# A change to a kernel

A Trainium2 kernel in raw Bass. Each change is traced through the code before it is run; then its result is given, and at the end why.

## The inputs

The reference program's inputs, by name, type and shape:

~~~text
x: float32 [2, 1024, 256]
ctx_1024: float32 [2, 154, 256]
fside_BxSxS2_0: float32 [2, 1024, 154]
mask_BxSxS2_ik1: int32 [2, 1024, 154]
g_xattn: float32 [4]
g_ffn: float32 [4]
L0_xattn_projection: float32 [64, 256]
L0_ffn_shared_w1: float32 [1024, 256]
L0_ffn_shared_w2: float32 [256, 1024]
L0_ffn_experts_w1: float32 [8, 1024, 256]
L0_ffn_experts_w2: float32 [8, 256, 1024]
L0_ffn_gate_w: float32 [8, 256]
L1_xattn_wq_k: float32 [256, 256]
L1_xattn_wq_b: float32 [256]
L1_xattn_wk_k: float32 [256, 256]
L1_xattn_wk_b: float32 [256]
L1_xattn_wv_k: float32 [256, 256]
L1_xattn_wv_b: float32 [256]
L1_xattn_wo_k: float32 [256, 256]
L1_xattn_wo_b: float32 [256]
L1_ffn_Wg: float32 [8, 256]
L1_ffn_W1: float32 [8, 512, 256]
L1_ffn_W2: float32 [8, 512, 256]
L1_ffn_W3: float32 [8, 256, 512]
L2_xattn_w_sim: float32 [768]
L2_xattn_b_sim: float32 [1]
L2_xattn_W_qv: float32 [1024, 256]
L2_xattn_b_qv: float32 [256]
L2_ffn_norm_weight: float32 [256]
L2_ffn_router_w: float32 [8, 256]
L2_ffn_sw1: float32 [256, 1024]
L2_ffn_sb1: float32 [1024]
L2_ffn_sw2: float32 [1024, 256]
L2_ffn_sb2: float32 [256]
L2_ffn_ew1: float32 [8, 256, 1024]
L2_ffn_eb1: float32 [8, 1024]
L2_ffn_ew2: float32 [8, 1024, 256]
L2_ffn_eb2: float32 [8, 256]
L3_xattn_W: float32 [256, 512]
L3_xattn_b: float32 [256]
L3_ffn_router_w: float32 [256, 8]
L3_ffn_router_b: float32 [8]
L3_ffn_sw1: float32 [256, 512]
L3_ffn_sb1: float32 [512]
L3_ffn_sw2: float32 [512, 256]
L3_ffn_sb2: float32 [256]
L3_ffn_rw1: float32 [8, 256, 512]
L3_ffn_rb1: float32 [8, 512]
L3_ffn_rw2: float32 [8, 512, 256]
L3_ffn_rb2: float32 [8, 256]
~~~

## The kernel

This version passes the check below. Parts that the changes do not touch are left out, as marked.

~~~python
from contextlib import ExitStack
import numpy as np
import concourse.bass as bass
from concourse import mybir
from concourse.alu_op_type import AluOpType as ALU
F32 = mybir.dt.float32
I32 = mybir.dt.int32
U32 = mybir.dt.uint32
ACT = mybir.ActivationFunctionType
AX = mybir.AxisListType
P = 128
D = 256
# ... lines 13 to 16 left out
NT = T // P
# ... lines 18 to 37 left out
def kernel_body(nc, a, out, xn_tokens, xn_rows, y_rows):
    with ExitStack() as ctx:
# ... lines 40 to 46 left out
        W = sb("W", [P, max(WSLOTS[l] * WSIZE[l] for l in range(LAYERS))])
        arena = sb("arena", [P, 4 * 1024])
        misc = sb("misc", [P, 2560])
        xn = sb("xn", [P, 2, D])
        xT = sb("xT", [P, 2, DK, P])
# ... lines 52 to 117 left out
        XNs = W[:, w_end:w_end + NT * D].rearrange("p (i n) -> p i n", i=NT)
# ... lines 119 to 137 left out
        TWO, ONE = [ps[5], ps[0]], [ps[5], ps[5]]
# ... lines 139 to 142 left out
        xn_ready, t_done, xT_ready = sem("xn_ready"), sem("t_done"), sem("xT_ready")
        xn_copied = sem("xn_copied")
        x_done = sem("x_done")
        set_pe, set_act, set_v, set_pool = sem("set_pe"), sem("set_act"), sem("set_v"), sem("set_pool")
        r_done, rf_ready, o_done = sem("r_done"), sem("rf_ready"), sem("o_done")
# ... lines 148 to 156 left out
        xn_stored, lg_done, lg_used = sems("xn_stored"), sem("lg_done"), sem("lg_used")
# ... lines 158 to 170 left out
        def wait(eng, s, value):
            if type(value) is int and value <= 0:
                return
            eng.wait_ge(s, value)
# ... lines 175 to 197 left out
        def token_tiles(eng, steps, body):
            def pair(q, b, end=False):
                for u in range(2):
                    body(2 * q + u, u, q, b, 0 if not end else (1 if u == 0 else 2))
            before = steps.count if steps else 0
            pair(0, 0)
            probe[0] = steps.count - before if steps else 0
            loop(eng, steps, 1, NTB // 2, lambda q: pair(q, 0))
            loop(eng, steps, NTB // 2, NT // 2 - 1, lambda q: pair(q, 1))
            pair(NT // 2 - 1, 1, True)
# ... lines 208 to 216 left out
        def expert_tiles(eng, steps, n, body, at=None, between=None):
# ... lines 218 to 235 left out
        FX = [0, 32, 64, 112]
        FX2 = 80
        FG = [16, 48, 96, 128]
# ... lines 239 to 243 left out
        def _(sp):
# ... lines 245 to 261 left out
            for l in range(LAYERS):
                def store_xn(i, u, q, b, last):
                    wait(sp, xn_ready, FG[l] + i + 1)
                    sp.dma_start(xn_tokens[bass.ds(i * P, P), :], xn[:, u, :]).then_inc(xn_stored[u], 16)
# ... lines 266 to 272 left out
                if SHARED[l]:
                    token_tiles(sp, None, store_xn)
# ... lines 275 to 314 left out
            token_tiles(sp, None, store_out)
            sp.wait_ge(out_stored, 16 * NT)
        @block.gpsimd
        def _(pool):
# ... lines 319 to 350 left out
            for l in range(LAYERS):
                if l == 1:
# ... lines 353 to 378 left out
                    def body(i, u, q, b, last):
                        if not last:
                            load(i + 2, u, q + 1)
                        if last < 2:
                            weigh(i + 1, 1 - u, q + u, [0])
                        if not last:
                            mask(i + 2, u, q + 1)
                        if last < 2:
                            weigh(i + 1, 1 - u, q + u, [1])
                    token_tiles(pool, None, body)
# ... lines 389 to 398 left out
                def scatter(i, u, q, b, last):
                    k = l // 2
                    wait(pool, sc_out[u], 32 * (NTB * k + q))
                    pool.dma_start(xn[:, u, :], xn_tokens[bass.ds(i * P, P), :]).then_inc(sc_in[u], 16)
# ... lines 403 to 405 left out
                    for k in range(TOPK):
                        pool.indirect_dma_start(xn_rows[:, :], bass.IndirectOffsetOnAxis(ap=idx[:, u, k, :], axis=0),
                                                xn[:, u, :], None).then_inc(sc_out[u], 16)
                if l % 2 == 0:
                    for u in range(2):
                        pool.wait_ge(xn_stored[u], 16 * NTB * sum(SHARED[:l + 1]))
                    token_tiles(pool, st, scatter)
                else:
                    pool.wait_ge(xn_copied, (l + 1) // 2 * NT + (NT if l == 3 else 0))
                    for i in range(NT):
                        for k in range(TOPK):
                            pool.indirect_dma_start(xn_rows[:, :],
                                                    bass.IndirectOffsetOnAxis(ap=pos[:, i, k:k + 1].bitcast(U32), axis=0),
                                                    XNs[:, i, :], None).then_inc(sc_all, 16)
# ... lines 420 to 439 left out
        def _(pe):
            def transpose_x(f, u, banks=TWO):
                wait(pe, xn_ready, f + 1)
                wait(pe, xT_ready, f - 1 if banks is TWO else f)
                for k in range(DK):
                    m = pe.transpose(banks[u][:, k * P:(k + 1) * P], xn[:, u, k * P:(k + 1) * P], ident[:, :])
                m.then_inc(t_done, 1)
            pe.wait_ge(consts, 12)
            pe.wait_ge(ctx_in, 16 * 9)
            for l in range(LAYERS):
                f0 = FX[l]
                if l == 0:
# ... lines 452 to 465 left out
                    def features(i, u):
                        wait(pe, xT_ready, f0 + i + 1)
                        wait(pe, rf_ready, i)
                        for k in range(DK):
                            m = pe.matmul(ps[2][0:M, 0:P], projT[:, k, :], xT[:, u, k, :],
# ... lines 471 to 475 left out
                    def body(i, u, q, b, last):
                        wait(pe, rf_ready, i + 1)
                        wait(pe, x_done, i - 1)
                        pe.matmul(ps[1 + 2 * u][:, 0:D + 1], rf[:, u, :], KVZ[:, b, :], start=True,
                                  stop=True).then_inc(o_done, 1)
                        if not last:
                            transpose_x(f0 + i + 2, u)
                        if last < 2:
                            features(i + 1, 1 - u)
                    token_tiles(pe, None, body)
                if l == 1:
# ... lines 487 to 503 left out
                    def queries(i, u):
                        wait(pe, xT_ready, f0 + i + 1)
                        wait(pe, q_ready, i)
                        for c in range(DK):
                            for k in range(DK):
                                m = pe.matmul(ps[1][:, c * P:(c + 1) * P], qkvo[:, 0, k, c * P:(c + 1) * P],
                                              xT[:, u, k, :], start=(k == 0), stop=(k == DK - 1))
# ... lines 511 to 553 left out
                    def project(i, u):
# ... lines 555 to 558 left out
                        m.then_inc(o_done, 1)
# ... lines 560 to 565 left out
                    def body(i, u, q, b, last, f0=f0):
                        first = type(i) is int and i == 0
                        if last < 2:
                            scores(i + 1, 1 - u, (i + 1) // NTB, 0)
                        if not last:
                            wait(pe, ot_ready, i - 1)
                            transpose_x(f0 + i + 2, u, ONE)
                        turn(i, u, 0)
                        turn(i, u, 1)
                        if last < 2:
                            scores(i + 1, 1 - u, (i + 1) // NTB, 1)
                        if not last:
                            wait(pe, x_done, NT + i - 1)
                            queries(i + 2, u)
                        product(i, b, 0)
                        product(i, b, 1)
                        if not first:
                            wait(pe, xT_ready, f0 + i + 3 if not last else f0 + NT)
                            turn_out(i - 1, 1 - u)
                        turn(i, u, 2)
                        turn(i, u, 3)
                        product(i, b, 2)
                        if not first:
                            wait(pe, q_ready, i + 3 if not last else NT)
                            project(i - 1, 1 - u)
                        turn(i, u, 4)
                        product(i, b, 3)
                        product(i, b, 4)
                    token_tiles(pe, None, body)
# ... lines 595 to 597 left out
                if l == 2:
# ... lines 599 to 605 left out
                    def similarity(i, u, b, n, used):
                        wait(pe, xT_ready, n + 1)
                        wait(pe, *used)
                        for k in range(DK):
                            pe.matmul(ps[2 - u][:, 0:S2], xT[:, u, k, :], CW[:, k, b, :], start=(k == 0), stop=False)
# ... lines 611 to 613 left out
                    def body(i, u, q, b, last, f0=f0):
                        similarity(i, u, b, f0 + i, (mx_ready, i - 1))
                        if not last:
                            transpose_x(f0 + i + 2, u)
                    token_tiles(pe, None, body)
                    pe.wait_ge(set_act, 4)
                    pe.wait_ge(xn_copied, 2 * NT)
# ... lines 621 to 644 left out
                    def project_x(i, u, b):
                        wait(pe, x_done, 2 * NT + i - 1)
                        for k in range(DK):
                            m = pe.matmul(ps[7 - u][:, 0:D], xT[:, u, k, :], hcW[:, b, k, :], start=(k == 0), stop=False)
                        m.then_inc(xpart_done, 1)
                    def project(i, u):
# ... lines 651 to 656 left out
                        m.then_inc(o_done, 1)
# ... lines 658 to 660 left out
                    def body(i, u, q, b, last, f1=f1):
                        turn(i, u)
                        project_x(i, u, b)
                        mix(i, u, b)
                        if last < 2:
                            similarity(i + 1, 1 - u, (i + 1) // NTB, f1 + i + 1, (a_ready, i))
                        if not last:
                            transpose_x(f1 + i + 2, u)
                        project(i, u)
                    token_tiles(pe, None, body)
                if l == 3:
# ... lines 672 to 680 left out
                    def body(i, u, q, b, last, f0=f0):
                        wait(pe, xT_ready, f0 + i + 1)
                        wait(pe, x_done, 3 * NT + i - 1)
                        for k in range(DK):
                            pe.matmul(ps[1 + 2 * u][:, 0:D], xT[:, u, k, :], W3x[:, 0, k, :], start=(k == 0), stop=False)
                        pe.matmul(ps[1 + 2 * u][:, 0:D], ones[0:1, :], rowB[0:1, b, :], start=False,
                                  stop=True).then_inc(o_done, 1)
                        if not last:
                            transpose_x(f0 + i + 2, u)
                    token_tiles(pe, None, body)
                g0 = FG[l]
                transpose_x(g0, 0)
                transpose_x(g0 + 1, 1)
                def body(i, u, q, b, last, g0=g0, l=l):
                    wait(pe, xT_ready, g0 + i + 1)
                    wait(pe, lg_used, l * NT + i - 1)
                    for k in range(DK):
                        m = pe.matmul(ps[6 - 2 * u][:, 0:E], xT[:, u, k, :], gateT[:, l, k, :], start=(k == 0), stop=(k == DK - 1))
                    m.then_inc(lg_done, 1)
                    if not last:
                        transpose_x(g0 + i + 2, u)
                token_tiles(pe, None, body)
                pe.wait_ge(rt_v, 2 * l + 2)
                cnt = Rt[:, 0:(NT + 1) * E]
                pe.matmul(ps[7][:, 0:(NT + 1) * E], ones[:, :], Rt[:, 136:136 + (NT + 1) * E], start=True, stop=False)
                pe.matmul(ps[7][:, 0:(NT + 1) * E], upper[:, :], cnt, start=False, stop=True).then_inc(rt_pe, 1)
                n, e0, up, hid = ETILES[l], EB0[l], UP[l], HID[l]
                nb, nh = up // 512, hid // P
                if SHARED[l]:
                    pe.wait_ge(w_shared, 16 * sum(SHARED[:l + 1]))
                def take(i, u, q):
                    wait(pe, xs_in[u], 16 * (EP[l][u] + q + 1))
                    wait(pe, exT_ready, e0 + i)
                    for k in range(DK):
                        m = pe.transpose(ps[5][:, k * P:(k + 1) * P], xs[:, u, k * P:(k + 1) * P], ident[:, :])
                    m.then_inc(et_done, 1)
                def upward(i, u):
                    wait(pe, exT_ready, e0 + i + 1)
                    wait(pe, w1_ready, e0 + i + 1)
                    wait(pe, hT_ready, e0 + i - 1)
                    for c in range(up // P):
                        for k in range(DK):
                            m = pe.matmul(ps[2 * u + c // 4][:, c % 4 * P:(c % 4 + 1) * P],
                                          w1[l % 2][u][:, k * up + c * P:k * up + (c + 1) * P],
                                          xT[:, u, k, :], start=(k == 0), stop=(k == DK - 1))
                    m.then_inc(u_done, 1)
                def downward(i, u):
                    at = i if SHARED[l] else i + NT
                    e = pe.value_load(etab[0:1, bass.ds(at, 1)], min_val=0, max_val=WSLOTS[l] - 1)
                    wait(pe, hT_ready, e0 + i + 1)
                    wait(pe, y_ready, e0 + i - 1)
                    for c in range(nh):
                        m = pe.matmul(ps[4 + 2 * u][:, 0:D], hT[:, u, c * P:(c + 1) * P],
                                      W[:, bass.ds(e * WSIZE[l] + (DK * up + c * D), D)],
                                      start=(c == 0), stop=(c == nh - 1))
                    m.then_inc(d_done, 1)
                take(0, 0, 0)
                take(1, 1, 0)
                upward(0, 0)
                take(2, 0, 1)
                def body(i, u, q, left):
                    if left > 0:
                        upward(i + 1, 1 - u)
                    if left > 2:
                        take(i + 3, 1 - u, q + 1 + u)
                    downward(i, u)
                expert_tiles(pe, None, n, body)
        @block.scalar
        def _(act):
# ... lines 750 to 755 stand in the diff
            nstd = 0
            for l in range(LAYERS):
                if l == 1:
                    act.wait_ge(set_pe, 3)
                    for c in range(DK):
                        m = act.activation(kT[:, c, :], ps[c][:, 0:B * S2], ACT.Identity, bias=bqk[:, 1, c:c + 1])
                    m.then_inc(set_act, 1)
                std(2 * l)
                if l == 0:
                    act.wait_ge(set_pe, 1)
                    act.activation(rfk[:, :, :, :].rearrange("p s b m -> p b s m"),
                                   ps[0][0:KH, 0:4 * M].rearrange("p (b s m) -> p b s m", b=B, s=2),
                                   ACT.Exp, scale=1.0 / 16.0).then_inc(set_act, 1)
                    def expo(i, u):
                        wait(act, r_done, i + 1)
                        wait(act, o_done, i - 1)
                        act.activation(rf[:, u, :], ps[2][0:M, 0:P], ACT.Exp, scale=1.0 / 16.0).then_inc(rf_ready, 1)
                    expo(0, 0)
                    def body(i, u, q, b, last):
                        if last < 2:
                            expo(i + 1, 1 - u)
                    token_tiles(act, None, body)
                if l == 1:
                    def queries(i, u):
                        wait(act, q_done, i + 1)
                        wait(act, s_done, 6 * (i - 1))
                        for c in range(DK):
                            m = act.activation(qT[:, u, c, :], ps[1][:, c * P:(c + 1) * P], ACT.Identity,
                                               bias=bqk[:, 0, c:c + 1])
                        m.then_inc(q_ready, 1)
                    def expo(i, u, c):
                        wait(act, mx1, 2 * i + c + 1)
                        for j in range(HC):
                            hh = c * HC + j
                            m = act.activation(PR[:, u, hh, :], PR[:, u, hh, :], ACT.Exp, bias=negm[:, u, hh:hh + 1],
                                               accum_out=rs[:, u, hh:hh + 1])
                        m.then_inc(e_ready, 1)
                    def copy(i, g):
                        wait(act, pt_done, 5 * i + g + 1)
                        wait(act, pv_done, 5 * i)
                        act.activation(PT[:, g, :], ps[0][:, :], ACT.Copy).then_inc(pt_a, 1)
                    queries(0, 0)
                    expo(0, 0, 0)
                    expo(0, 0, 1)
                    queries(1, 1)
                    def body(i, u, q, b, last):
                        copy(i, 1)
                        if not last:
                            queries(i + 2, u)
                        if last < 2:
                            expo(i + 1, 1 - u, 0)
                        copy(i, 3)
                        if last < 2:
                            expo(i + 1, 1 - u, 1)
                    token_tiles(act, None, body)
                if l == 2:
                    def body(i, u, q, b, last):
                        wait(act, xn_ready, FX[2] + i + 1)
                        act.activation(XN[:, i, :], xn[:, u, :], ACT.Copy).then_inc(xn_copied, 1)
                    token_tiles(act, None, body)
                    act.wait_ge(set_v, 7)
                    for b in range(B):
                        m = act.activation(EB[:, b * NTB:(b + 1) * NTB], MX[:, b * NTB:(b + 1) * NTB], ACT.Exp,
                                           bias=small[:, 10 + b:11 + b], scale=-1.0, accum_out=small[:, 8 + b:9 + b])
                        m.then_inc(set_act, 1)
                    def expo(i, u):
                        wait(act, s_done, 6 * NT + NT + i + 1)
                        wait(act, at_done, i - 1)
                        wait(act, simset, 3)
                        act.activation(A2[:, u, :], ps[2 - u][:, 0:S2], ACT.Exp, bias=MX[:, i:i + 1] if type(i) is int
                                       else MX[:, bass.ds(i, 1)], accum_out=rs[:, u, 0:1]).then_inc(a_ready, 1)
                    expo(0, 0)
                    def body(i, u, q, b, last):
# ... lines 829 to 843 stand in the diff
                    act.wait_ge(route, 2)
                    act.activation(Rt[:, 136:264], Rt[:, 264:392], ACT.Exp).then_inc(rt_act, 1)
                else:
                    act.wait_ge(gate_in, l + 1)
                    act.activation(g2[:, :], g2[:, :], ACT.Exp).then_inc(rt_act, 1)
                n, e0, nh = ETILES[l], EB0[l], HID[l] // P
                def body(i, u, q, left):
                    if l == 0:
                        wait(act, u_done, e0 + i + 1)
                        wait(act, d_done, e0 + i - 1)
                        for k in range(2):
                            m = act.activation(hT[:, u, k * 512:(k + 1) * 512], ps[2 * u + k][:, :], ACT.Silu)
                        m.then_inc(hT_ready, 1)
                    elif l == 1:
                        wait(act, u_done, e0 + i + 1)
                        wait(act, hT_ready, e0 + i - 1)
                        act.activation(half[:, u, :], ps[2 * u][:, :], ACT.Silu).then_inc(half_ready, 1)
                    else:
                        e = act.value_load(etab[0:1, bass.ds(i, 1)], min_val=0, max_val=E)
                        wait(act, u_done, e0 + i + 1)
                        wait(act, d_done, e0 + i - 1)
                        for c in range(nh):
                            m = act.activation(hT[:, u, c * P:(c + 1) * P],
                                               ps[2 * u + c // 4][:, c % 4 * P:(c % 4 + 1) * P],
                                               ACT.Relu if l == 2 else ACT.Gelu,
                                               bias=b1T[:, bass.ds(e * nh + c, 1)])
                        m.then_inc(hT_ready, 1)
                if l >= 2:
                    act.wait_ge(b2_in, 32 * (l - 1))
                expert_tiles(act, None, n, body)
        @block.vector
        def _(v):
            st = [Steps(v, v_step[0])]
            def then(ins):
                st[0].then(ins)
            def col(t, i):
                return t[:, bass.ds(i, 1)]
            def rstd(n):
                v.wait_ge(std_ready, n + 1)
                then(v.reciprocal(RSTD[:, :], STD[:, :]))
            def norm(i, u, f, extra=()):
                wait(v, t_done, f - 1)
                for s, k in extra:
                    wait(v, s, k)
                return v.tensor_scalar(xn[:, u, :], X[:, i, :], MV[:, i, 0:1], col(RSTD, i), ALU.subtract, ALU.mult)
            def take(u, f, used, banks=TWO):
                wait(v, t_done, f + 1)
                for s, k in used:
                    wait(v, s, k)
                v.tensor_copy(xT[:, u, :, :].rearrange("p k n -> p (k n)"), banks[u][:, 0:D]).then_inc(xT_ready, 1)
            def finish(i, s):
                alone(v)
                v.bn_stats(st6[:, i, :], X[:, i, :]).then_inc(s, 1)
            def gather_statistics(s, count):
                v.wait_ge(s, count)
                for i in range(NT):
                    v.bn_aggr(MV[:, i, :], st6[:, i, :]).then_inc(stats, 1)
            def setup(l, stp):
                for u in range(2):
                    v.wait_ge(y_stored[u], 16 * STORES[u] * l)
                if l == 1:
# ... lines 905 to 953 left out
            for l in range(LAYERS):
                if l:
                    st[0] = Steps(v, v_step[l])
                f0, tgx, tgf = FX[l], tg[:, l:l + 1], tg[:, LAYERS + l:LAYERS + l + 1]
                stp = st[0]
                rstd(2 * l)
                if l == 0:
                    norm(0, 0, f0).then_inc(xn_ready, 1)
                    norm(1, 1, f0 + 1).then_inc(xn_ready, 1)
# ... lines 963 to 967 left out
                    take(0, f0, ())
                    def body(i, u, q, b, last):
                        if not last:
                            norm(i + 2, u, f0 + i + 2).then_inc(xn_ready, 1)
                        if last < 2:
                            take(1 - u, f0 + i + 1, [(r_done, i)])
                        v.wait_ge(o_done, i + 1)
                        then(v.tensor_scalar(small[:, 12 + u:13 + u], ps[1 + 2 * u][:, D:D + 1], 8e-6, None, ALU.add))
                        then(v.reciprocal(small[:, 14 + u:15 + u], small[:, 12 + u:13 + u]))
                        st[0].then(v.scalar_tensor_tensor(X[:, i, :], ps[1 + 2 * u][:, 0:D], small[:, 14 + u:15 + u],
                                                          X[:, i, :], ALU.mult, ALU.add))
                        finish(i, x_done)
                    token_tiles(v, stp, body)
                if l == 1:
# ... lines 982 to 1001 left out
                    def final(i):
                        wait(v, o_done, NT + i + 1)
# ... lines 1004 to 1006 left out
                    def turned(i, u):
                        wait(v, ot_done, i + 1)
                        wait(v, o_done, NT + i - 1)
                        v.tensor_copy(oT[:, u, :], ps[5][:, 0:D]).then_inc(ot_ready, 1)
                    norm(0, 0, f0).then_inc(xn_ready, 1)
                    take(0, f0, (), ONE)
                    norm(1, 1, f0 + 1).then_inc(xn_ready, 1)
                    take(1, f0 + 1, (), ONE)
# ... lines 1015 to 1017 left out
                    def body(i, u, q, b, last):
                        first = type(i) is int and i == 0
                        if not last:
                            norm(i + 2, u, f0 + i + 2).then_inc(xn_ready, 1)
                        if last < 2:
                            logits(i + 1, 1 - u, 0)
                        copy(i, 0)
                        if not last:
                            take(u, f0 + i + 2, [(q_done, i + 1)], ONE)
                        if last < 2:
                            maxima(i + 1, 1 - u, 0)
                            logits(i + 1, 1 - u, 1)
                        if not first:
                            turned(i - 1, 1 - u)
                        copy(i, 2)
                        if last < 2:
                            maxima(i + 1, 1 - u, 1)
                        copy(i, 4)
                        if not first:
                            final(i - 1)
                        else:
                            for _ in range(2):
                                stp.mark(v.engine_nop())
                        wait(v, e_ready, 2 * (i + 1))
                        then(v.reciprocal(rr[:, u, :], rs[:, u, :]))
                        wait(v, pv_done, 5 * (i + 1))
                        v.tensor_tensor(obuf[:, u, :].rearrange("p (h d) -> p h d", h=HEADS),
                                        ps[7][:, 0:D].rearrange("p (h d) -> p h d", h=HEADS),
                                        rr[:, u, :].unsqueeze(2).to_broadcast([P, HEADS, DH]), ALU.mult).then_inc(on_ready, 1)
                    token_tiles(v, stp, body)
                    turned(NT - 1, 1)
                    final(NT - 1)
                if l == 2:
                    norm(0, 0, f0).then_inc(xn_ready, 1)
                    norm(1, 1, f0 + 1).then_inc(xn_ready, 1)
                    take(0, f0, ())
                    def body(i, u, q, b, last):
                        if not last:
                            norm(i + 2, u, f0 + i + 2, [(xn_copied, NT + i + 1)]).then_inc(xn_ready, 1)
                        if last < 2:
                            take(1 - u, f0 + i + 1, [(s_done, 6 * NT + i)])
                        wait(v, s_done, 6 * NT + i + 1)
                        v.tensor_reduce(col(MX, i), ps[2 - u][:, 0:S2], AX.X, ALU.max, negate=True).then_inc(mx_ready, 1)
                    token_tiles(v, stp, body)
                    v.wait_ge(mx_ready, NT)
                    for b in range(B):
                        m = v.tensor_reduce(small[:, 4 + b:5 + b], MX[:, b * NTB:(b + 1) * NTB], AX.X, ALU.min, negate=True)
                        stp.mark(m)
                    v.wait_ge(v_step[2], stp.count)
                    v.engine_nop().then_inc(set_v, 1)
                    v.wait_ge(set_pool, 1)
                    v.tensor_scalar(small[:, 10:12], small[:, 6:8], -1.0, None, ALU.mult).then_inc(set_v, 1)
                    v.wait_ge(set_pe, 6)
                    v.wait_ge(xw_in, 16 * 8)
                    then(v.reciprocal(small[:, 12:14], ps[6][:, 4:6]))
                    for b in range(B):
                        stp.mark(v.tensor_scalar(csum[:, b, :], ps[6][:, 2 * b:2 * b + 2], small[:, 12 + b:13 + b], None, ALU.mult))
                    v.wait_ge(v_step[2], stp.count)
                    for b in range(B):
                        for k in range(DK):
                            m = v.scalar_tensor_tensor(hcW[:, b, k, :], Wqv[:, 3 * DK + k, :], csum[:, b, k:k + 1],
                                                       Wqv[:, k, :], ALU.mult, ALU.add)
                    stp.mark(m)
                    stp.then(v.tensor_scalar(qvrow, qvrow, tgx, None, ALU.mult))
                    v.engine_nop().then_inc(simset, 1)
                    f1 = FX2
                    def soften(i, u):
                        wait(v, a_ready, i + 1)
                        then(v.reciprocal(rr[:, u, 0:1], rs[:, u, 0:1]))
                        v.tensor_scalar(A2[:, u, :], A2[:, u, :], rr[:, u, 0:1], None, ALU.mult).then_inc(an_ready, 1)
                    norm(0, 0, f1).then_inc(xn_ready, 1)
                    take(0, f1, ())
                    norm(1, 1, f1 + 1).then_inc(xn_ready, 1)
                    take(1, f1 + 1, ())
                    soften(0, 0)
                    def final(i, u):
                        wait(v, o_done, 2 * NT + i + 1)
                        then(v.scalar_tensor_tensor(X[:, i, :], ps[7 - u][:, 0:D], tgx, X[:, i, :], ALU.mult, ALU.add))
                        then(v.tensor_tensor(X[:, i, :], X[:, i, :], qvrow, ALU.add))
                        finish(i, x_done)
                    def body(i, u, q, b, last):
                        if not last:
                            norm(i + 2, u, f1 + i + 2).then_inc(xn_ready, 1)
                        wait(v, at_done, i + 1)
                        wait(v, hq_done, i - 1)
                        v.tensor_copy(AT2[0:KH, u, :], ps[3][0:KH, 0:D]).then_inc(at_ready, 1)
                        if type(i) is int and i == 0:
                            for _ in range(2):
                                stp.mark(v.engine_nop())
                        else:
                            final(i - 1, 1 - u)
                        wait(v, hq_done, i + 1)
                        wait(v, o_done, 2 * NT + i - 1)
                        v.tensor_copy(hqT[:, u, :], ps[4][:, 0:D]).then_inc(hq_ready, 1)
                        wait(v, hq_ready, 2 * i + 1)
                        v.tensor_tensor(xhT[:, u, :], hqT[:, u, :], xT[:, u, :, :].rearrange("p k n -> p (k n)"),
                                        ALU.mult).then_inc(hq_ready, 1)
                        if last < 2:
                            soften(i + 1, 1 - u)
                        if not last:
                            take(u, f1 + i + 2, [(xpart_done, i + 1)])
                    token_tiles(v, stp, body)
                    final(NT - 1, 1)
# ... lines 1121 to 1132 stand in the diff
                    token_tiles(v, stp, body)
                gather_statistics(x_done, (l + 1) * NT)
                g0 = FG[l]
                rstd(2 * l + 1)
                if l == 2:
                    then(v.tensor_tensor(VT[:, :], RSTD[:, :], RSTD[:, :], ALU.mult))
                    v.tensor_tensor(VT[:, :], VT[:, :], MV[:, :, 1], ALU.mult).then_inc(rt_v, 1)
                    v.wait_ge(rt_act, 3)
                    then(v.reciprocal(VT[:, :], STD[:, :]))
                    then(v.tensor_tensor(RSTD[:, :], RSTD[:, :], VT[:, :], ALU.mult))
                    v.wait_ge(xw_in, 16 * 9)
                else:
                    v.engine_nop().then_inc(rt_v, 1)
                LG = Rt[:, 136:264]
                def normg(i, u):
                    f = g0 + i
                    used = []
                    if SHARED[l]:
                        used.append((xn_stored[u], 16 * (NTB * sum(SHARED[:l]) + (i - u) // 2)))
                    if l % 2:
                        used.append((xn_copied, (l - 1) * NT + i - 1))
                    m = norm(i, u, f, used)
                    if l == 2:
                        then(m)
                        m = v.tensor_tensor(xn[:, u, :], xn[:, u, :], nwrow, ALU.mult)
# ... lines 1158 to 1169 stand in the diff
                v.wait_ge(lg_used, NT * (l + 1))
                sc3 = LG.rearrange("p (i e) -> p i e", e=E)
                SC = LG
                t16 = small[:, 0:16]
                bc = lambda ap: ap.unsqueeze(2).to_broadcast([P, NT, E])
                tmp = Rt[:, 264:392]
                tmp3 = tmp.rearrange("p (i e) -> p i e", e=E)
                if l == 2:
                    v.engine_nop().then_inc(route, 1)
                    v.wait_ge(rt_act, 4)
                    then(v.tensor_copy(LG, Rt[:, 896:1024]))
                if l == 3:
                    then(v.tensor_tensor(sc3, sc3, rb3[:, :].unsqueeze(1).to_broadcast([P, NT, E]), ALU.add))
                    then(v.tensor_reduce(t16, sc3, AX.X, ALU.max))
                    then(v.tensor_tensor(tmp3, sc3, bc(t16), ALU.subtract))
                    v.engine_nop().then_inc(route, 1)
                    v.wait_ge(rt_act, 5)
                    then(v.tensor_reduce(t16, sc3, AX.X, ALU.add))
                    then(v.reciprocal(t16, t16))
                    then(v.tensor_tensor(sc3, sc3, bc(t16), ALU.mult))
                down3 = downb[:, :].unsqueeze(1).to_broadcast([P, NT, E])
                oh = [Rt[:, 392:520].rearrange("p (i e) -> p i e", e=E), Rt[:, 520:648].rearrange("p (i e) -> p i e", e=E)]
                best = [g1, g2]
                for k in range(TOPK):
                    then(v.tensor_reduce(best[k][:, :], sc3, AX.X, ALU.max))
                    then(v.tensor_tensor(tmp3, sc3, bc(best[k][:, :]), ALU.is_equal))
                    then(v.tensor_tensor(tmp3, tmp3, down3, ALU.mult))
                    then(v.tensor_reduce(t16, tmp3, AX.X, ALU.max))
                    then(v.tensor_tensor(oh[k], down3, bc(t16), ALU.is_equal))
                    if k == 0:
                        then(v.scalar_tensor_tensor(sc3, oh[0], -3.0e38, sc3, ALU.mult, ALU.add))
                then(v.memset(Rt[:, NT * E:(NT + 1) * E], 0.0))
                cnt3 = Rt[:, 0:NT * E].rearrange("p (i e) -> p i e", e=E)
                then(v.tensor_tensor(cnt3, oh[0], oh[1], ALU.add))
                before3 = Rt[:, 136:136 + (NT + 1) * E].rearrange("p (i e) -> p i e", e=E)
                stp.mark(v.memset(Rt[:, 136:136 + E], 0.0))
                for e in range(E):
                    stp.mark(v.tensor_tensor_scan(before3[:, 1:NT + 1, e], ones[:, 0:NT], cnt3[:, :, e], 0.0,
                                                  ALU.mult, ALU.add))
                v.wait_ge(v_step[l], stp.count)
                v.engine_nop().then_inc(rt_v, 1)
                if l < 2:
                    then(v.tensor_tensor(g2[:, :], g2[:, :], g1[:, :], ALU.subtract))
                    v.engine_nop().then_inc(gate_in, 1)
                    v.wait_ge(rt_act, l + 1)
                    then(v.tensor_scalar(t16, g2[:, :], 1.0, None, ALU.add))
                    then(v.reciprocal(g1[:, :], t16))
                    then(v.tensor_tensor(g2[:, :], g2[:, :], g1[:, :], ALU.mult))
                elif l == 2:
                    then(v.tensor_tensor(t16, g1[:, :], g2[:, :], ALU.add))
                    then(v.tensor_scalar(t16, t16, 1e-6, None, ALU.add))
                    then(v.reciprocal(t16, t16))
                    then(v.tensor_tensor(g1[:, :], g1[:, :], t16, ALU.mult))
                    then(v.tensor_tensor(g2[:, :], g2[:, :], t16, ALU.mult))
                n, e0, nh, up = ETILES[l], EB0[l], HID[l] // P, UP[l]
                def take_e(i, u):
                    wait(v, et_done, e0 + i + 1)
                    wait(v, u_done, e0 + i - 1)
                    v.tensor_copy(xT[:, u, :, :].rearrange("p k n -> p (k n)"), ps[5][:, 0:D]).then_inc(exT_ready, 1)
                def expert_weights(i, u):
                    at = i if SHARED[l] else i + NT
# ... lines 1231 to 1274 left out
                def body(i, u, q, left):
                    if left > 1:
                        expert_weights(i + 2, u)
                    if left > 2:
                        take_e(i + 3, 1 - u)
                    if l == 1 and left > 0:
                        hidden(i + 1, 1 - u)
                    if l >= 2:
                        e = v.value_load(etab[0:1, bass.ds(i, 1)], min_val=0, max_val=E)
                    wait(v, d_done, e0 + i + 1)
                    if shared_tiles[0]:
                        if l >= 2:
                            v.tensor_tensor(ybuf[:, u, :], ps[4 + 2 * u][:, 0:D], b2b[:, bass.ds(e * D, D)], ALU.add).then_inc(y_sum, 1)
                            wait(v, y_sum, NT * (l - 2) + i + 1)
                            v.scalar_tensor_tensor(X[:, i, :], ybuf[:, u, :], tgf, X[:, i, :], ALU.mult,
                                                   ALU.add).then_inc(y_ready, 1)
                        else:
                            v.scalar_tensor_tensor(X[:, i, :], ps[4 + 2 * u][:, 0:D], tgf, X[:, i, :], ALU.mult,
                                                   ALU.add).then_inc(y_ready, 1)
                    else:
                        stored = q - NT // 2 if SHARED[l] else q
                        wait(v, y_stored[u], 16 * (STORES[u] * l + stored))
                        if l >= 2:
                            m = v.tensor_tensor(ybuf[:, u, :], ps[4 + 2 * u][:, 0:D], b2b[:, bass.ds(e * D, D)], ALU.add)
                        else:
                            m = v.tensor_copy(ybuf[:, u, :], ps[4 + 2 * u][:, 0:D])
                        m.then_inc(y_ready, 1)
# ... lines 1302 to 1308 left out
                def body(i, u, q):
                    wait(v, y_in[u], 32 * (NT // 4 * l + q + 1))
                    then(v.scalar_tensor_tensor(X[:, i, :], ygat[:, u, 0, :], col(g1, i), X[:, i, :], ALU.mult, ALU.add))
                    then(v.scalar_tensor_tensor(X[:, i, :], ygat[:, u, 1, :], col(g2, i), X[:, i, :], ALU.mult, ALU.add))
                    finish(i, c_done)
# ... lines 1314 to 1375 left out
~~~

## The check

Each version is built for the chip and then run in the instruction-level simulator with its race detector on. The run must end, and the outputs must be finite and agree with the reference within bounds. A version can fail by a data race, a semaphore race, a deadlock, NaN or inf, wrong values, a read of memory that it has not written, or a refusal by the build. The simulator fills memory that was never written with NaN and refuses most reads of bytes that still belong to an earlier tile.

## Change 1, to the kernel above

~~~diff
--- before.py
+++ after.py
@@ -750,6 +750,10 @@
             act.wait_ge(ctx_in, 16 * 9)
             act.activation(tg[:, :], small[:, 16:24], ACT.Tanh).then_inc(tg_ready, 1)
             act.wait_ge(consts, 12)
+            def take(i, u, f, used):
+                wait(act, t_done, f + i + 1)
+                wait(act, *used)
+                act.activation(xT[:, u, :, :].rearrange("p k n -> p (k n)"), TWO[u][:, 0:D], ACT.Copy).then_inc(xT_ready, 1)
             def std(n):
                 wait(act, stats, NT * (n + 1))
                 act.activation(STD[:, :], MV[:, :, 1], ACT.Sqrt, bias=eps[:, 0:1]).then_inc(std_ready, 1)
@@ -829,15 +833,19 @@
                         if last < 2:
                             expo(i + 1, 1 - u)
                     token_tiles(act, None, body)
+                if l == 3:
+                    token_tiles(act, None, lambda i, u, q, b, last: take(i, u, FX[3], (o_done, 3 * NT + i - 1)))
                 std(2 * l + 1)
-                if l % 2:
-                    def body(i, u, q, b, last):
-                        wait(act, xn_ready, FG[l] + i + 1)
-                        act.activation(XNs[:, i, :], xn[:, u, :], ACT.Copy).then_inc(xn_copied, 1)
-                    token_tiles(act, None, body)
                 if l == 2:
                     act.wait_ge(rt_v, 2 * l + 1)
                     act.activation(STD[:, :], VT[:, :], ACT.Sqrt, bias=eps[:, 1:2]).then_inc(rt_act, 1)
+                def body(i, u, q, b, last):
+                    if l % 2:
+                        wait(act, xn_ready, FG[l] + i + 1)
+                        act.activation(XNs[:, i, :], xn[:, u, :], ACT.Copy).then_inc(xn_copied, 1)
+                    take(i, u, FG[l], (lg_done, l * NT + i - 1))
+                token_tiles(act, None, body)
+                if l == 2:
                     act.wait_ge(route, 1)
                     act.activation(Rt[:, 896:1024], Rt[:, 136:264], ACT.Sigmoid).then_inc(rt_act, 1)
                 elif l == 3:
@@ -1121,12 +1129,9 @@
                 if l == 3:
                     norm(0, 0, f0).then_inc(xn_ready, 1)
                     norm(1, 1, f0 + 1).then_inc(xn_ready, 1)
-                    take(0, f0, ())
                     def body(i, u, q, b, last):
                         if not last:
                             norm(i + 2, u, f0 + i + 2).then_inc(xn_ready, 1)
-                        if last < 2:
-                            take(1 - u, f0 + i + 1, [(o_done, 3 * NT + i)])
                         wait(v, o_done, 3 * NT + i + 1)
                         then(v.scalar_tensor_tensor(X[:, i, :], ps[1 + 2 * u][:, 0:D], tgx, X[:, i, :], ALU.mult, ALU.add))
                         finish(i, x_done)
@@ -1158,12 +1163,9 @@
                     m.then_inc(xn_ready, 1)
                 normg(0, 0)
                 normg(1, 1)
-                take(0, g0, ())
                 def body(i, u, q, b, last):
                     if not last:
                         normg(i + 2, u)
-                    if last < 2:
-                        take(1 - u, g0 + i + 1, [(lg_done, l * NT + i)])
                     wait(v, lg_done, l * NT + i + 1)
                     m = v.tensor_copy(LG[:, bass.ds(i * E, E)], ps[6 - 2 * u][:, 0:E]).then_inc(lg_used, 1)
                 token_tiles(v, stp, body)
~~~

### Trace

1. The diff in order.
 - Hunk 1 adds an ACT helper `take`: PSUM `TWO[u]` (ps[5] or ps[0]) to `xT[:, u]`. It waits on `t_done` and one other semaphore, and increments `xT_ready`.
 - Hunk 2 gives ACT layer 3's takes before `std(7)`. It moves the `XNs` copy after the layer 2 `STD` activation and adds a take per gate tile, in every layer.
 - Hunk 3 drops the Vector takes of layer 3.
 - Hunk 4 drops the Vector takes of the gate phase.

2. Legality and names of the new instruction. `TWO` is set in the enclosing body and `xT` is a tile in fp32 use. The input is 256 fp32 columns of one bank, and the output is SBUF. The Trainium skill (PSUM page) allows ScalarE to read PSUM, and `ACT.Copy` out of `ps[0]` into `PT` is already an operation here. Call shapes agree: `take(i, u, FX[3], (o_done, ...))` unpacks through `wait(act, *used)`. Sums such as `f + i + 1` have the same form as `FX[2] + i + 1`, so dynamic indices work.

3. Do the thresholds match those removed? The old call took tile i+1 with `(lg_done, l * NT + i)`, so tile i, from tile 1 on, waited for l*NT+i-1, which is the new value. At layer 0, tiles 0 and 1 give -1 and 0 and are skipped. Tile 2 waits for 1, tile 8 for 7 and tile 15 for 14. For layer 3, tile 0 waits `o_done` 47 where the old one had no extra wait. Layers 0 to 2 leave `o_done` at 48, so this is already met. Tile 15 waits for 62. The `t_done` wait is f+i+1: at FG[0]=16, tiles 0, 8 and 15 need 17, 25 and 32. These equal the old values.

4. `xT_ready` now has two incrementing engines. Can ACT's increment stand in for a late Vector one? The sequence of bases is 0, 16, 32, 48, 64, 80, 96, 112, 128.
 - Vector to ACT at 16: `transpose_x(16, 0)` alone waits only for 15. However, PE's layer 0 body earlier ran `features(15, 1)`, which waits `xT_ready` 16. ACT needs `t_done` 17, which follows that wait on PE.
 - At 48, `queries(15)` waits f0+16 = 48 before the gate transposes.
 - At 96, `similarity` for tile 15 waits f1+16 = 96.

 All three handovers toward ACT are closed.

5. The reverse handover, ACT to Vector, happens at 32 and 64. PE's gate body waits `xT_ready` g0+16 before incrementing `lg_done` for tile 15. Vector waits for that `lg_done`, then `lg_used`, before anything later. So its take for 33 or 65 cannot be early. At 112 and 128 both sides are ACT. No wait can be met by the wrong engine's increment.

6. Is `xT[:, 0]` free when ACT writes at gate tile 0, where the `lg_done` wait is skipped or old? The last readers are PE matmuls of the preceding block. The Trainium skill on TensorE says that matmuls complete in program order, and `t_done` sits on the transpose itself, issued after them. Vector also reads `xT` in layer 2 for `xhT`. That instruction increments `hq_ready`, and ACT's `std(5)` waits `stats`, reached only after all `x_done`, so Vector's last read also lies behind that chain. For layer 3 tile 0, the earlier writer is Vector's `take_e` and the reader is `upward`. PE waited `exT_ready` for each before issuing transpose 112. Both chains reach ACT through `t_done`.

7. Inside the loop: tile 2 rewrites `xT[:, 0]` after `lg_done` l*NT+1, so tile 0's gate matmul is complete. Tile 15 rewrites slot 1 after `lg_done` l*NT+14, so tile 13 was read. Layer 3 does the same with `o_done`.

8. After the gate phase, Vector's `take_e(0)` writes `xT[:, 0]`, last written by ACT. Vector has waited `lg_done` for all 16, whose matmuls waited ACT's increments. The write-after-write is ordered.

9. PSUM banks. ACT reads ps[5] for even tiles and ps[0] for odd ones. PE's transpose f+2 into the same bank waits `xT_ready` f+1, hence the take of f has completed. Gate logits use ps[6] and ps[4]; layer 3 outputs use ps[1] and ps[3]. After the loop PE may write ps[7], ps[5] for experts and ps[0] for `upward`. It has waited g0+16, so ACT's last reads of ps[5] and ps[0] are done. No collision follows.

10. Could the merged odd-layer ACT loop deadlock? Trip 0, layer 1: ACT copies `XNs` tile 0 (xn_ready 49) and takes at `t_done` 49. PE needs `xn_ready` 49 and `xT_ready` 47, both available. Vector body 0 runs `normg(2)`, which needs `t_done` 49 and `xn_copied` 1, both produced before ACT's first take finishes. It then waits `lg_done` 17, which needs only take 0. Trip 2: the ACT copy needs `xn_ready` 51 from `normg(2)`. The take needs `t_done` 51, issued in PE body 0, and `lg_done` 17, also from body 0. Trip 8 has the same distances. The last copy needs `xn_ready` 64, given in Vector body 13, which needs `xn_copied` 14 and `t_done` 62. Nothing points forward.

11. Layer 2 order on ACT: `std(5)`, then `rt_v` 5 and the second Sqrt with `rt_act` 3, then the takes. Vector waits `rt_act` 3 before `normg(0, 0)`. Had the takes come first they would have blocked; the diff places Sqrt first. Afterwards `route` 1 arrives once all `lg_used` are in. In layer 3, `std(7)` follows the takes and needs `x_done` 64, which only the takes let through.

12. Vector lost the take waits. Its `norm` overwrites `xn` under its own `t_done` f-1 wait, plus `xn_stored` and `xn_copied`, all kept. The logits copy keeps `lg_done` l*NT+i+1. The removed takes were not marked in `Steps`, so `st.count` per trip and thus the loop's step totals are unchanged. The layer 3 setup lines of PE (672 to 680) are left out; nothing printed makes them depend on a Vector take.

13. Forecast: the riskiest access is ACT's first gate write of `xT[:, 0]`, together with its increment on the shared `xT_ready`. It is closed by PE's wait for the previous block's last `xT_ready` and by `wait(act, t_done, f + i + 1)`. No fault was found, so a pass is expected.

Verdict before the run: it passes the check (chance of passing: 90 in 100).

### Result

The version passed the check.

## Why change 1 passed

A near version deadlocked:

~~~text
DeadlockException: Deadlock detected!
simulate(): machine quiescent with 7 timeline(s) still parked — deadlock:
  Core 0: ACT waits for PE, PE waits for DVE, DVE waits for ACT.
  The program has branches, so an instruction said to be still to come may never run.
  Core 0: ACT is stuck at I-7372 (EventSemaphore, just before kernel.py:756): t_done (Sem117) is 96 and must be >= 97. PE I-5138 (Matmult, kernel.py:445) would add 1, but comes 2 instructions after I-5136, where PE is stuck; 23 more instructions would add to it.
[cut]
~~~

From that version to this one:

~~~diff
--- before.py
+++ after.py
@@ -837,4 +837,7 @@
                     token_tiles(act, None, lambda i, u, q, b, last: take(i, u, FX[3], (o_done, 3 * NT + i - 1)))
                 std(2 * l + 1)
+                if l == 2:
+                    act.wait_ge(rt_v, 2 * l + 1)
+                    act.activation(STD[:, :], VT[:, :], ACT.Sqrt, bias=eps[:, 1:2]).then_inc(rt_act, 1)
                 def body(i, u, q, b, last):
                     if l % 2:
@@ -844,6 +847,4 @@
                 token_tiles(act, None, body)
                 if l == 2:
-                    act.wait_ge(rt_v, 2 * l + 1)
-                    act.activation(STD[:, :], VT[:, :], ACT.Sqrt, bias=eps[:, 1:2]).then_inc(rt_act, 1)
                     act.wait_ge(route, 1)
                     act.activation(Rt[:, 896:1024], Rt[:, 136:264], ACT.Sigmoid).then_inc(rt_act, 1)
~~~

The easiest place to break was layer 2, where ACT takes over the gate tiles' `xT` copies. The dependencies in the code decide it: `normg` cannot start until Vector passes `v.wait_ge(rt_act, 3)`. PE cannot transpose a gate tile until `normg` gives `xn_ready`, and ACT's take needs that transpose's `t_done`.

This version issues `act.activation(STD[:, :], VT[:, :], ACT.Sqrt, bias=eps[:, 1:2]).then_inc(rt_act, 1)` before the takes. It depends on `rt_v` 5, which Vector gives before waiting for `rt_act` 3, so the chain runs forward.

The near version issued that Sqrt after `token_tiles(act, None, body)`. Its message has ACT stuck at `t_done` 96, needing 97. `FG[2]` is 96, so this is the first layer 2 take. PE I-5138 would add the 1 but comes 2 instructions after I-5136, where PE is stuck, likely on `xn_ready` 97. DVE waits for ACT, likely at `rt_act` 3. The message names the cycle ACT, PE, DVE but not these last two semaphores.

The original kernel had no ACT take in the gate phase, so ACT reached the Sqrt in layer 2 without needing a gate transpose.

The trace in hindsight. Step 11 decided it: "Had the takes come first they would have blocked", which is what the near version's run shows. The code of both versions waits for the same `rt_v` 5 and `rt_act` 3. Recounted: gate takes need `t_done` 97 first in layer 2; the handovers at 16, 48 and 96 are covered by `features`, `queries` and `similarity` for tile 15; the layer 3 takes wait for `o_done` 47 to 62. Step 12 notes that PE's layer 3 setup is left out, and step 6 leans on partly printed layer 2 code for the `xhT` read; the pass settles both in the simulator. The chip was not run.

To carry over. When an in-order engine takes over copies that wait on another engine's output, check that every increment of its own that the awaited output depends on is issued before the copy that waits for it, layer by layer.
